# A change to a kernel

A Trainium2 kernel in raw Bass for eight cores. Each change is traced through the code before it is run; then its result is given, and at the end why.

## The inputs

The reference program's inputs, by name, type and shape, before any split over the cores:

~~~text
L0_attn_x: float32 [4, 4096, 1024]
L0_attn_A_ssm: float32 [1024, 16]
L0_attn_B_ssm: float32 [1024, 16]
L0_attn_C_ssm: float32 [1024, 16]
L0_attn_D_ssm: float32 [1024]
L0_attn_scale1: float32 [1024]
L0_attn_scale2: float32 [1024]
L0_attn_w1: float32 [1024, 4096]
L0_attn_b1: float32 [4096]
L0_attn_w2: float32 [4096, 1024]
L0_attn_b2: float32 [1024]
L0_ffn_g_shared: float32 [1024]
L0_ffn_W1_s: float32 [2, 1024, 4096]
L0_ffn_b1_s: float32 [2, 4096]
L0_ffn_W2_s: float32 [2, 4096, 1024]
L0_ffn_b2_s: float32 [2, 1024]
L0_ffn_g_routed: float32 [1024]
L0_ffn_W1_r: float32 [8, 1024, 4096]
L0_ffn_b1_r: float32 [8, 4096]
L0_ffn_W2_r: float32 [8, 4096, 1024]
L0_ffn_b2_r: float32 [8, 1024]
L0_ffn_centroids: float32 [1024, 8]
~~~

## The kernel

This version passes the check below. Parts that the changes do not touch are left out, as marked.

~~~python
import contextlib
import numpy as np
import ml_dtypes
import concourse.bass as bass
import concourse.mybir as mybir
from concourse.bass_utils import run_bass_kernel_spmd
F32 = mybir.dt.float32
BF16 = mybir.dt.bfloat16
AF = mybir.ActivationFunctionType
ALU = mybir.AluOpType
AX = mybir.AxisListType
D = 1024
G = 8
NS = 16
HID = 4096
NH = HID // 128
NER, NES = 8, 2
EPS_LN = 1e-5
EPS_RMS = 1e-6
EPS_FFN = 1.1920929e-7
TT = 512
NCORES = 8
U32 = mybir.dt.uint32
SLOTS = (4, 4, 4, 4, 4, 4, 3, 3, 2, 2, 2, 2, 1, 1, 1)
NI = len(SLOTS)
T0 = [sum(SLOTS[:i]) for i in range(NI + 1)]
NPT = T0[NI]
BT = 512
NSLOT = 8
NCH = 16
BATCH, SEQ = 4, 4096
CL = 16
CB = 64
NG4 = 32
def build_program(NT=4):
    TC = NT * TT
    NC = TC // CL
    NTG = TC // 128
    nc = bass.Bass("TRN2", target_bir_lowering=False)
    dr = {}
    def din(name, shape, dt=F32):
        dr[name] = nc.dram_tensor(name, list(shape), dt, kind="ExternalInput")
    din("x", (TC, D))
    din("xp", (TC, D))
    din("W1a", (NCH * 128, 2048))
    din("W2a", (NCH * 128, 2048))
    din("W1s", (NES * NCH * 128, 2048))
    din("W2s", (NES * NCH * 128, 2048))
    din("W1r", (NER * NCH * 128, 2048))
    din("W2r", (NER * NCH * 128, 2048))
    din("A_c", (128, 2048))
    din("B_c", (128, 2048))
    din("C_c", (128, 2048))
    din("A_t", (128, 128))
    din("B_t", (128, 128))
    din("C_t", (128, 128))
    din("s1_c", (128, 128))
    din("D_c", (128, 128))
    din("DTC", (128, 20))
    din("SHIFT", (128, CL * 128))
    din("SAMEQ", (128, 128))
    din("SAMEJ", (128, 128))
    din("SAMEJB", (128, 128), BF16)
    din("s2_r", (128, G))
    din("gs_r", (128, G))
    din("gr_r", (128, G))
    din("b1a_r", (128, NH))
    din("b1s_r", (128, NES * NH))
    din("b1r_t", (NER * 128, NH))
    din("b2r", (NER, D))
    din("b2a0", (128, D))
    din("b2s0", (128, D))
    din("b2s1", (128, D))
    din("cent_r", (128, G * NER))
    din("IDENT", (128, 128))
    din("ONESBF", (128, 128), BF16)
    din("IDENTB", (128, 128), BF16)
    din("TRI", (128, 128), BF16)
    din("IOTAS", (128, 96))
    out_h = nc.dram_tensor("out", [TC, D], F32, kind="ExternalOutput")
    z_d = nc.dram_tensor("z_d", [TC, D], F32, kind="Internal")
    xs_d = nc.dram_tensor("xs_d", [NPT * 128, D], BF16, kind="Internal")
    y_d = nc.dram_tensor("y_d", [NPT * 128, D], F32, kind="Internal")
    es = contextlib.ExitStack()
    with es:
        def sbt(name, shape, dt=F32):
            return es.enter_context(nc.sbuf_tensor(name, list(shape), dt))
        def sem(name):
            return es.enter_context(nc.semaphore(name))
        XB = sbt("XB", (128, 2 * G * TC))
        BIG = XB[:, 0:G * TC]
        XR = XB[:, G * TC:2 * G * TC]
        MXS = sbt("MXS", (128, 8192))
        SCR = sbt("SCR", (128, 9536))
        COEF = sbt("COEF", (128, 320))
        BIA = sbt("BIA", (128, (1 + NES) * NH))
        B1T = sbt("B1T", (128, 2 * NH))
        B2ROW = sbt("B2ROW", (128, D))
        CENT = sbt("CENT", (128, G * NER))
        IOT = sbt("IOT", (128, 96))
        IDE = sbt("IDE", (128, 128))
        IDB = sbt("IDB", (128, 128), BF16)
        TRI = sbt("TRIB", (128, 128), BF16)
        ONE = sbt("ONE", (128, 128), BF16)
        CONSTV = sbt("CONSTV", (128, 16))
        ps = [es.enter_context(nc.psum_tensor(f"ps{i}", [128, TT], F32))
              for i in range(8)]
        ld_ssm = sem("ld_ssm")
        ld_const = sem("ld_const")
        ld_x = [sem(f"ld_x{i}") for i in range(4)]
        st_z = [sem(f"st_z{i}") for i in range(4)]
        ld_zx = sem("ld_zx")
        ld_b2a = sem("ld_b2a")
        ld_ring = [sem(f"ld_ring{i}") for i in range(NSLOT)]
        ld_b2s = sem("ld_b2s")
        zero_xs = sem("zero_xs")
        put_xs = sem("put_xs")
        ld_xs = sem("ld_xs")
        ld_b1 = [sem("ld_b1_0"), sem("ld_b1_1")]
        ld_b2 = sem("ld_b2")
        st_y = [sem(f"st_y{i}") for i in range(4)]
        ld_y = [sem("ld_y0"), sem("ld_y1")]
        st_out = sem("st_out")
        dve_done = sem("dve_done")
        AT = {}
        act_set = sem("act_set")
        act_tc = sem("act_tc")
        act_sq = sem("act_sq")
        act_st = sem("act_st")
        act_norm = sem("act_norm")
        act_tw = sem("act_tw")
        act_z = sem("act_z")
        act_inv = sem("act_inv")
        act_mb = sem("act_mb")
        act_x = sem("act_x")
        act_st4 = sem("act_st4")
        act_acc = sem("act_acc")
        act_sig = sem("act_sig")
        act_u = sem("act_u")
        act_r = sem("act_r")
        pe_tc = sem("pe_tc")
        pe_sum = sem("pe_sum")
        pe_sq = sem("pe_sq")
        pe_v = sem("pe_v")
        pe_y = sem("pe_y")
        pe_zs = sem("pe_zs")
        pe_mt = sem("pe_mt")
        pe_xt = sem("pe_xt")
        pe_lg = sem("pe_lg")
        pe_cs = sem("pe_cs")
        pe_ut = sem("pe_ut")
        pe_rk = sem("pe_rk")
        pe_u1 = sem("pe_u1")
        pe_u2 = sem("pe_u2")
        pe_tr = sem("pe_tr")
        pe_r1 = sem("pe_r1")
        pe_r2 = sem("pe_r2")
        block = es.enter_context(nc.Block())
        CONSTS = (0.0, 1.0, -0.5, -1.0, EPS_LN, EPS_RMS, EPS_FFN)
        for i, val in enumerate(CONSTS):
            nc.const_aps.register(F32, float(val), CONSTV[:, i:i + 1])
        Vc = MXS[:, 0:2048]
        Tc = MXS[:, 2048:4096]
        Wc = MXS[:, 4096:6144]
        Ac = SCR[:, 0:2048]
        Bc = SCR[:, 2048:4096]
        Cc = SCR[:, 4096:6144]
        (S1C, DC, At, Bt, Ct, T1, T2) = [
            SCR[:, 6144 + 128 * i:6272 + 128 * i] for i in range(7)]
        SHIFT = MXS[:, 6144:8192]
        SAMEQ = SCR[:, 7288:7416]
        SAMEJ = SCR[:, 7416:7544]
        SAMEJB = SCR[:, 7544:7608].bitcast(BF16)
        DTN = SCR[:, 7608:7624]
        DTP = SCR[:, 7624:7625]
        J15 = SCR[:, 7625:7626]
        IS15 = SCR[:, 7626:7627]
        dA16 = SCR[:, 7640:7768]
        KV = SCR[:, 7768:7896]
        (MU, VAR_, VE_, RS_, QV_, NT2) = [
            SCR[:, 7896 + 256 * i:8152 + 256 * i] for i in range(6)]
        AAc = B2ROW[:, 0:256]
        ABc = B2ROW[:, 256:512]
        RR = B2ROW[:, 512:640]
        INV = B2ROW[:, 640:768]
        MS = B2ROW[:, 768:896]
        XBc = XB[:, :].rearrange("p (c g) -> p c g", g=128)
        XRc = XR.rearrange("p (c g) -> p c g", g=128)
        mbf = BIG[:, 0:8192].bitcast(BF16)
        ZER = SCR[:, 8192:9216]
        def sqx(i):
            o = 6144 + (i % 2) * 1024
            return MXS[:, o:o + 1024].bitcast(BF16).rearrange(
                "p (c g) -> p c g", g=32)
        def Te(g):
            o = (g % 16) * 128
            return SCR[:, o:o + 128]
        def We(g):
            o = 6144 + (g % 16) * 128
            return MXS[:, o:o + 128]
        def Ve(g):
            o = 4096 + (g % 8) * 128
            return SCR[:, o:o + 128]
        def Sb(g):
            o = 2048 + (g % 8) * 256
            return SCR[:, o:o + 256]
        def sqz(k):
            o = 5120 + (k % 2) * 256
            return SCR[:, o:o + 256].bitcast(BF16)
        def z4(k):
            return XRc[:, :, 4 * k:4 * k + 4]
        def chunks(h, q, c0, c1):
            o = h * G * TC + c0 * 128
            return XB[q * 16:(q + 1) * 16, o:o + (c1 - c0) * 128].rearrange(
                "p (c g) -> p c g", g=128)
        def rows(t, q, c0, c1):
            return t[c0 * CL:c1 * CL, q * 128:(q + 1) * 128].rearrange(
                "(c j) g -> j c g", j=CL)
        xn_bf = MXS[:, :].bitcast(BF16)
        xn_v = xn_bf.rearrange("p (dg t) -> p dg t", t=TC)
        def cv8(i):
            return COEF[:, 280 + i * G:280 + (i + 1) * G]
        MVB = 8192 + 1208
        R8 = [SCR[:, 8192 + 128 * i:8192 + 128 * (i + 1)] for i in range(7)]
        LG, SG, M1, M2, EX, TQ, CU = R8
        MB = SCR[:, 9088:9152].bitcast(BF16)
        MV = SCR[:, 9152:9184]
        ST6 = SCR[:, 9184:9208]
        C16 = [SCR[:, 9208 + 16 * i:9208 + 16 * (i + 1)] for i in range(16)]
        (VE, RS, NT_, QV, I4, AA, AB, S1, SB, G1, G2, DN, PF, P1F, P2F,
         SM) = C16
        P1U = P1F.bitcast(U32)
        P2U = P2F.bitcast(U32)
        CS8 = SCR[:, 9464:9472]
        NB8 = SCR[:, 9472:9480]
        CB8 = SCR[:, 9480:9488]
        BS8 = SCR[:, 9488:9496]
        EID = SCR[:, 9496:9511]
        IDX = COEF[:, 0:NI * NCH].bitcast(U32)
        BIX = COEF[:, 240:255].bitcast(U32)
        EIX = COEF[:, 255:270].bitcast(U32)
        IO8 = IOT[:, 0:8]
        CI = IOT[:, 23:39]
        SIZE = IOT[:, 40:55]
        BASE = IOT[:, 55:70]
        TIE = IOT[:, 70:78]
        K128 = IOT[:, 78:94]
        def g3(ap, e=8):
            return ap.rearrange("p (g e) -> p g e", e=e)
        def over_e(col, e=8):
            return col.unsqueeze(2).broadcast_to(
                [col.shape[0], col.shape[1], e])
        def over_g(row, g):
            return row.unsqueeze(1).broadcast_to(
                [row.shape[0], g, row.shape[1]])
        OH = XR[:, 14336:14456]
        SW = XR[:, 14456:14576]
        SC_ = XR[:, 14576:14696]
        RST = XR[:, 14696:14816]
        LO15 = XR[:, 14816:14831]
        PA = XR[:, 14848:15088]
        PB = XR[:, 15088:15328]
        PC = XR[:, 15328:15568]
        uh_all = XR[:, 0:8192].bitcast(BF16)
        uh_all = XR[:, 0:8192].bitcast(BF16)
        hR = XR[:, 0:8192].bitcast(BF16)
        hF = XR[:, 0:4096].bitcast(BF16)
        hS = XR[:, 8192:12288].bitcast(BF16)
        xs_sb = XR[:, 12288:14336].bitcast(BF16)
        B2T = XR[:, 12288:13312]
        XT = [XR[:, 8192:9216], XR[:, 9216:10240]]
        ZX = XR[:, 4096:12288]
        xgT = [XR[:, 14336:16384].bitcast(BF16),
               XR[:, 10240:12288].bitcast(BF16)]
        ygat = [[XR[:, (2 * a + b) * 1024:(2 * a + b + 1) * 1024]
                 for b in range(2)] for a in range(2)]
        MEAN = MV.rearrange("p (g c) -> p g c", c=2)[:, :, 0]
        VAR = MV.rearrange("p (g c) -> p g c", c=2)[:, :, 1]
        def uh(tg):
            return uh_all[:, tg * 1024:(tg + 1) * 1024]
        def acc(tg, dmh=None):
            if dmh is None:
                return BIG[:, tg * 1024:(tg + 1) * 1024]
            return BIG[:, tg * 1024 + dmh * 512:tg * 1024 + (dmh + 1) * 512]
        def ystage(s_):
            return XR[:, 8192 + s_ * 512:8192 + (s_ + 1) * 512]
        def ring(j):
            o = (j % NSLOT) * 1024
            return SCR[:, o:o + 1024].bitcast(BF16)
        def ps_bf(i):
            return ps[i][:, :].bitcast(BF16)
        NF = 8
        NU = NF + NES * 8
        NSSM = 13
        NCONST = 11
        DC_N = 40
        @block.vector
        def _(vector):
            n = [0]
            def done(ins, *key):
                ins.then_inc(dve_done, 1)
                n[0] += 1
                if key:
                    AT[key] = n[0]
            def own():
                vector.wait_ge(dve_done, n[0])
            def tt_(out, a, c, op, *key):
                own()
                done(vector.tensor_tensor(out, a, c, op), *key)
            def ts_(out, a, s1, s2, op0, op1, *key):
                own()
                done(vector.tensor_scalar(out, a, s1, s2, op0, op1), *key)
            def stt_(out, a, s, c, op0, op1, *key):
                own()
                done(vector.scalar_tensor_tensor(out, a, s, c, op0, op1),
                     *key)
# ... lines 317 to 347 left out
            for sb in range(4):
# ... lines 349 to 358 left out
                done(vector.reduce_sum(
                    va, ps[b0 + 1][:, :].rearrange("p (c g) -> p c g", g=8),
                    AX.X), "sums", sb)
                ts_(mu, mu, 1.0 / D, None, ALU.mult, ALU.bypass)
                tt_(nt, mu, mu, ALU.mult)
                stt_(va, va, 1.0 / D, nt, ALU.mult, ALU.subtract)
                ts_(ve, va, EPS_LN, None, ALU.add, ALU.bypass, "ve0", sb)
                own()
                done(vector.reciprocal(qv, ve))
# ... lines 368 to 384 left out
            def expand_v(k):
                if k >= 2:
                    vector.wait_ge(pe_v, k - 1)
                o = 4096 + (k % 2) * 512
                done(vector.tensor_tensor(
                    SCR[:, o:o + 512].rearrange("p (g q n) -> p g q n",
                                                q=G, n=NS),
                    gn3(Vc)[:, 4 * k:4 * k + 4, :].unsqueeze(2)
                    .broadcast_to([128, 4, G, NS]),
                    SAMEQ.rearrange("p (q n) -> p q n", n=NS).unsqueeze(1)
                    .broadcast_to([128, 4, G, NS]), ALU.mult), "ve", k)
            def add_y(k):
                vector.wait_ge(pe_y, k + 1)
                done(vector.tensor_tensor(
                    z4(k), z4(k), over_e(RR, 4), ALU.mult))
                own()
                done(vector.tensor_tensor(
                    z4(k), z4(k),
                    ps[4 + k % 3][:, :].rearrange("p (g c) -> p c g", g=4),
                    ALU.add), "z", k)
# ... lines 405 to 428 left out
            for blk in range(17):
                if blk < 16:
                    for c in range(8 * blk, 8 * blk + 2):
                        done(vector.tensor_scalar(
                            mbf[:, c * 128:(c + 1) * 128], XRc[:, c, :],
                            INV[:, c:c + 1], None, ALU.mult, ALU.bypass),
                            "mb", blk)
                if blk > 0:
# ... lines 437 to 491 left out
            done(vector.tensor_copy(CS8, ps[6][:, 0:8]), "cs")
            ts_(VE, VAR, EPS_LN, None, ALU.add, ALU.bypass, "ve")
            own()
            done(vector.reciprocal(QV, VE))
# ... lines 496 to 502 left out
            stt_(AB, MEAN, -1.0, AA, ALU.mult, ALU.mult)
            ts_(S1, RS, 1.0, None, ALU.add, ALU.bypass)
            stt_(SB, MEAN, -1.0, RS, ALU.mult, ALU.mult, "coef4")
            own()
# ... lines 507 to 539 left out
            vector.wait_ge(act_sig, 1)
            ts_(SG, SG, 1.0, None, ALU.add, ALU.bypass)
            own()
            done(vector.reciprocal(SG, SG))
# ... lines 544 to 577 left out
            for i, size in enumerate(SLOTS):
# ... lines 579 to 586 left out
                done(vector.max(TQ[:, 8:16], TQ[:, 0:8]))
                ts_(oh, TQ[:, 0:8], TQ[:, 8:9], None, ALU.is_equal,
                    ALU.bypass)
                stt_(NB8, oh, -float(size), NB8, ALU.mult, ALU.add)
# ... lines 591 to 607 left out
            done(vector.reduce_sum(EID, g3(SW), AX.X))
            stt_(IDX.rearrange("p (b c) -> p b c", c=NCH), over_e(EID, NCH),
                 float(NCH * 128), over_g(CI, NI), ALU.mult, ALU.add)
            ts_(BIX, EID, 128.0, CI[:, 0:1], ALU.mult, ALU.add)
            own()
# ... lines 613 to 637 left out
            def xg_evac(i):
                for tt in range(SLOTS[i]):
                    vector.wait_ge(pe_tr, T0[i] + tt + 1)
                    bank = (4 if i == 0 else 4 - 4 * ((i - 1) % 2)) + tt
                    done(vector.tensor_tensor(
                        xgT[i % 2].rearrange("p (dg t) -> p dg t", t=BT)
                        [:, :, tt * 128:(tt + 1) * 128],
                        ps_bf(bank).rearrange("p (dg t) -> p dg t", t=128),
                        over_e(cv8(4), 128), ALU.mult), "xg", i, tt)
# ... lines 647 to 670 left out
        def _(scalar):
# ... lines 672 to 696 left out
            for sb in range(4):
                c0 = sb * CB
                scalar.wait_ge(ld_x[sb], 128)
                for s_ in range(4):
                    i = 4 * sb + s_
# ... lines 702 to 724 left out
            def expand_tw(b):
# ... lines 726 to 732 left out
                o = (8 * b % 16) * 128
                for src, dst in ((Tc, SCR[:, o:o + 1024]),
                                 (Wc, MXS[:, 6144 + o:7168 + o])):
                    for q in range(G):
                        scalar.activation(
                            dst.rearrange(
                                "p (g q i) -> p g q i", q=G, i=CL)
                            [:, :, q, :],
                            src.rearrange("p (i g) -> p g i", g=128)
                            [:, 8 * b:8 * b + 8, :],
                            AF.Copy, scale=SAMEQ[:, q * CL:q * CL + 1]
                            ).then_inc(act_tw, 1)
            def square_z(k):
                scalar.wait_ge(dve_done, AT[("z", k)])
                if k >= 2:
                    scalar.wait_ge(pe_zs, k - 1)
                scalar.activation(
                    sqz(k).rearrange("p (c g) -> p c g", g=4), z4(k),
                    AF.Square).then_inc(act_z, 1)
# ... lines 752 to 837 left out
        def _(tensor):
# ... lines 839 to 846 left out
            for sb in range(4):
                c0 = sb * CB
                b0 = 2 * (sb % 2)
                tensor.wait_ge(ld_x[sb], 128)
                if sb >= 2:
                    tensor.wait_ge(dve_done, AT[("sums", sb - 2)])
# ... lines 853 to 867 left out
            def to_states(k):
                tensor.wait_ge(dve_done, AT[("ve", k)])
                if k >= 2:
                    tensor.wait_ge(dve_done, AT[("scan", k - 2)])
                for gi in range(4):
                    g = 4 * k + gi
                    ins = tensor.matmul(
                        ps[2 * (k % 2) + gi // 2][:, (gi % 2) * 256:
                                                  (gi % 2 + 1) * 256],
                        Ve(g), XBc[:, :, g], start=True, stop=True)
                ins.then_inc(pe_v, 1)
            def sum_squares(k):
                tensor.wait_ge(act_z, k + 1)
                tensor.matmul(ps[7][:, :], SAMEJB, sqz(k), start=(k == 0),
                              stop=(k == NG4 - 1)).then_inc(pe_zs, 1)
# ... lines 883 to 914 left out
                        ps_bf(4 + blk % 4)[:, c * 128:(c + 1) * 128],
                        mbf[:, (8 * blk + c) * 128:(8 * blk + c + 1) * 128],
                        IDB[:, :])
                ins.then_inc(pe_mt, 1)
            def unit(u):
                hid = hF if u < NF else hS
                for kind in range(2):
                    j = u * 4 + kind
                    tensor.wait_ge(ld_ring[j % NSLOT], 16 * (j // NSLOT + 1))
                    w1c = ring(j)
                    for hs in range(2):
                        for tq in range(NT):
                            l = (kind * 2 + hs) * NT + tq
                            k = u * 16 + l
                            if k >= 4:
                                tensor.wait_ge(act_u, k - 3)
                            if kind == 0 and hs == 0 and u == 0:
                                tensor.wait_ge(dve_done,
                                               AT[("mT", tq * 4 + 3)])
                            if kind == 0 and hs == 0 and u == NF:
                                tensor.wait_ge(dve_done,
                                               AT[("xnT", tq * 4 + 3)])
                            last = None
                            for dg in range(G):
                                last = tensor.matmul(
                                    ps[l % 4][:, :],
                                    w1c[:, dg * 256 + hs * 128:
                                        dg * 256 + (hs + 1) * 128],
                                    xn_bf[:, dg * TC + tq * TT:
                                          dg * TC + (tq + 1) * TT],
                                    start=(dg == 0), stop=(dg == G - 1))
                            last.then_inc(pe_u1, 1)
                if u == NF:
                    tensor.wait_ge(dve_done, AT[("mb",)])
                    tensor.matmul(ps[4][:, 0:128], TRI[:, :], MB,
                                  start=True, stop=True)
                    tensor.matmul(ps[5][:, 0:128], ONE[:, :], MB,
                                  start=True, stop=True).then_inc(pe_rk, 1)
                    tensor.wait_ge(dve_done, AT[("rank",)])
                for dmh in range(2):
                    j = u * 4 + 2 + dmh
                    tensor.wait_ge(ld_ring[j % NSLOT], 16 * (j // NSLOT + 1))
                    w2c = ring(j)
                    for tg in range(NTG):
                        k = u * 32 + dmh * 16 + tg
                        if dmh == 0 and tg % 4 == 0:
                            tensor.wait_ge(act_u, u * 16 + 12 + tg // 4 + 1)
                        if k >= 4:
                            tensor.wait_ge(dve_done, AT[("u2", k - 4)])
                        last = None
                        for hsub in range(4):
                            last = tensor.matmul(
                                ps[4 + k % 4][:, :],
                                hid[:, hsub * TC + tg * 128:
                                    hsub * TC + (tg + 1) * 128],
                                w2c[:, hsub * 512:(hsub + 1) * 512],
                                start=(hsub == 0), stop=(hsub == 3))
                        last.then_inc(pe_u2, 1)
            for u in range(NF):
                unit(u)
            tensor.wait_ge(dve_done, AT[("ones32",)])
            tensor.wait_ge(act_u, NF * 16)
            last = None
            for dg in range(G):
                last = tensor.matmul(ps[6][:, 0:8], EX,
                                     CENT[:, dg * 8:(dg + 1) * 8],
                                     start=(dg == 0), stop=(dg == G - 1))
            last.then_inc(pe_cs, 1)
            def logits(tg):
                tensor.wait_ge(act_x, 2 * tg + 2)
                if tg >= 2:
                    tensor.wait_ge(dve_done, AT[("lgraw", tg - 2)])
                last = None
                for dg in range(G):
                    last = tensor.matmul(
                        ps[4 + tg % 2][:, 0:8],
                        XT[tg % 2][:, dg * 128:(dg + 1) * 128],
                        CENT[:, dg * 8:(dg + 1) * 8],
                        start=(dg == 0), stop=(dg == G - 1))
                last.then_inc(pe_lg, 1)
            for tg in range(NTG):
                b0 = (tg % 2) * 2
                if tg >= 2:
                    tensor.wait_ge(act_x, 2 * (tg - 1))
                for dg in range(G):
                    ins = tensor.transpose(
                        ps[b0 + dg // 4][:, (dg % 4) * 128:
                                         (dg % 4 + 1) * 128],
                        acc(tg)[:, dg * 128:(dg + 1) * 128], IDE[:, :])
                ins.then_inc(pe_xt, 1)
                if tg > 0:
                    logits(tg - 1)
            logits(NTG - 1)
            for tg in range(NTG):
                tensor.wait_ge(dve_done, AT[("uh", tg)])
                if tg >= 2:
                    tensor.wait_ge(dve_done, AT[("xnT", tg - 2)])
                else:
                    tensor.wait_ge(dve_done, AT[("cs",)])
                for dg in range(G):
                    ins = tensor.transpose(
                        ps_bf(6 + tg % 2)[:, dg * 128:(dg + 1) * 128],
                        uh(tg)[:, dg * 128:(dg + 1) * 128], IDB[:, :])
                ins.then_inc(pe_ut, 1)
            for u in range(NF, NU):
                unit(u)
            def transposes(i, bank):
                tensor.wait_ge(ld_xs, 16 * (i + 1))
                for tt in range(SLOTS[i]):
                    for dg in range(G):
                        ins = tensor.transpose(
                            ps_bf(bank + tt)[:, dg * 128:(dg + 1) * 128],
                            xs_sb[:, tt * 1024 + dg * 128:
                                  tt * 1024 + (dg + 1) * 128], IDB[:, :])
                    ins.then_inc(pe_tr, 1)
            tensor.wait_ge(dve_done, AT[("u2", NU * 32 - 1)])
            tensor.wait_ge(act_u, NU * 16)
            transposes(0, 4)
            for i in range(NI):
                base = 4 * (i % 2)
                other = 4 - base
                j0 = NU * 4 + i * 32
                tensor.wait_ge(dve_done, AT[("xg", i, SLOTS[i] - 1)])
                if i > 0:
                    tensor.wait_ge(dve_done, AT[("y", i - 1, 0)])
                for hc in range(NCH):
                    j = j0 + hc
                    tensor.wait_ge(ld_ring[j % NSLOT], 16 * (j // NSLOT + 1))
                    w1c = ring(j)
                    for hs in range(2):
                        hsub = hc * 2 + hs
                        if hsub >= 4:
                            tensor.wait_ge(act_r, i * NH + hsub - 3)
                        last = None
                        for dg in range(G):
                            last = tensor.matmul(
                                ps[base + hsub % 4][:, 0:128 * SLOTS[i]],
                                w1c[:, dg * 256 + hs * 128:
                                    dg * 256 + (hs + 1) * 128],
                                xgT[i % 2][:, dg * BT:
                                           dg * BT + 128 * SLOTS[i]],
                                start=(dg == 0), stop=(dg == G - 1))
                        last.then_inc(pe_r1, 1)
                    if hc == 11 and i + 1 < NI:
                        if i > 0:
                            tensor.wait_ge(dve_done, AT[("y", i - 1, 1)])
                        transposes(i + 1, other)
                if i + 1 < NI:
                    tensor.wait_ge(dve_done, AT[("xg", i + 1, SLOTS[i + 1] - 1)])
                elif i > 0:
                    tensor.wait_ge(dve_done, AT[("y", i - 1, 1)])
                for dmh in range(2):
                    bank = other if dmh == 0 else base
                    if dmh == 1:
                        tensor.wait_ge(act_r, (i + 1) * NH)
                    for h4 in range(8):
                        j = j0 + NCH + dmh * 8 + h4
                        tensor.wait_ge(ld_ring[j % NSLOT],
                                       16 * (j // NSLOT + 1))
                        w2c = ring(j)
                        last = None
                        for hq in range(4):
                            hsub = h4 * 4 + hq
                            if dmh == 0:
                                tensor.wait_ge(act_r, i * NH + hsub + 1)
                            for tt in range(SLOTS[i]):
                                last = tensor.matmul(
                                    ps[bank + tt][:, :],
                                    hR[:, hsub * BT + tt * 128:
                                       hsub * BT + (tt + 1) * 128],
                                    w2c[:, hq * 512:(hq + 1) * 512],
                                    start=(hsub == 0), stop=(hsub == NH - 1))
                        last.then_inc(pe_r2, 1)
        @block.gpsimd
        def _(gpsimd):
            gpsimd.wait_ge(pe_zs, NG4)
            def freed(j):
                if j < NU * 4:
                    u, kind = j // 4, j % 4
                    if kind < 2:
                        gpsimd.wait_ge(pe_u1, u * 16 + (kind + 1) * 8)
                    else:
                        gpsimd.wait_ge(pe_u2, u * 32 + (kind - 1) * 16)
                else:
                    i, kind = (j - NU * 4) // 32, (j - NU * 4) % 32
                    if kind < NCH:
                        gpsimd.wait_ge(pe_r1, i * NH + (kind + 1) * 2)
                    else:
                        gpsimd.wait_ge(pe_r2, i * 16 + kind - NCH + 1)
            def put_rows():
                gpsimd.wait_ge(dve_done, AT[("idx",)])
                gpsimd.wait_ge(zero_xs, 16 * NPT)
                for tg in range(NTG):
                    for pu in (P1U, P2U):
                        gpsimd.indirect_dma_start(
                            out=xs_d[:, :],
                            out_offset=bass.IndirectOffsetOnAxis(
                                ap=pu[:, tg:tg + 1], axis=0),
                            in_=uh(tg), in_offset=None
                            ).then_inc(put_xs, 16)
            for u in range(NU):
                e, c = u // 8, u % 8
                for kind in range(4):
                    j = u * 4 + kind
                    if j >= NSLOT:
                        freed(j - NSLOT)
                    ch = c * 2 + kind if kind < 2 else (kind - 2) * 8 + c
                    if u < NF:
                        src = dr["W1a" if kind < 2 else "W2a"]
                    else:
                        src = dr["W1s" if kind < 2 else "W2s"]
                        ch += (e - 1) * NCH
                    gpsimd.dma_start(out=ring(j),
                                     in_=src[ch * 128:(ch + 1) * 128, :]
                                     ).then_inc(ld_ring[j % NSLOT], 16)
                if u == NF + 2:
                    put_rows()
            for i in range(NI):
                j0 = NU * 4 + i * 32
                if i >= 2:
                    gpsimd.wait_ge(act_r, (i - 1) * NH)
                gpsimd.indirect_dma_start(
                    out=B1T[:, (i % 2) * NH:(i % 2 + 1) * NH],
                    out_offset=None, in_=dr["b1r_t"][:, :],
                    in_offset=bass.IndirectOffsetOnAxis(
                        ap=BIX[:, i:i + 1], axis=0)
                    ).then_inc(ld_b1[i % 2], 16)
                for hc in range(NCH):
                    j = j0 + hc
                    freed(j - NSLOT)
                    gpsimd.indirect_dma_start(
                        out=ring(j), out_offset=None, in_=dr["W1r"][:, :],
                        in_offset=bass.IndirectOffsetOnAxis(
                            ap=IDX[:, i * NCH + hc:i * NCH + hc + 1], axis=0)
                        ).then_inc(ld_ring[j % NSLOT], 16)
                if i == 0:
                    gpsimd.wait_ge(dve_done, AT[("acc0", NTG - 1)])
                else:
                    gpsimd.wait_ge(dve_done, AT[("y", i - 1, 1)])
                gpsimd.indirect_dma_start(
                    out=B2ROW[:, :], out_offset=None, in_=dr["b2r"][:, :],
                    in_offset=bass.IndirectOffsetOnAxis(
                        ap=EIX[:, i:i + 1], axis=0)
                    ).then_inc(ld_b2, 16)
                for kk in range(NCH):
                    j = j0 + NCH + kk
                    freed(j - NSLOT)
                    gpsimd.indirect_dma_start(
                        out=ring(j), out_offset=None, in_=dr["W2r"][:, :],
                        in_offset=bass.IndirectOffsetOnAxis(
                            ap=IDX[:, i * NCH + kk:i * NCH + kk + 1], axis=0)
                        ).then_inc(ld_ring[j % NSLOT], 16)
            for s_ in range(4):
                gpsimd.wait_ge(st_y[s_], 16 * ((2 * NPT + 3 - s_) // 4))
            for tg in range(NTG):
                if tg >= 2:
                    gpsimd.wait_ge(dve_done, AT[("out", tg - 2)])
                for kk, pu in enumerate((P1U, P2U)):
                    gpsimd.indirect_dma_start(
                        out=ygat[tg % 2][kk], out_offset=None,
                        in_=y_d[:, :],
                        in_offset=bass.IndirectOffsetOnAxis(
                            ap=pu[:, tg:tg + 1], axis=0)
                        ).then_inc(ld_y[tg % 2], 16)
        @block.sync
        def _(sync):
            def put_y(i):
                for dmh in range(2):
                    for tt in range(SLOTS[i]):
                        k = 2 * T0[i] + dmh * SLOTS[i] + tt
                        r0 = (T0[i] + tt) * 128
                        sync.wait_ge(dve_done, AT[("y", i, dmh)]
                                     - SLOTS[i] + 1 + tt)
                        sync.dma_start(
                            out=y_d[r0:r0 + 128, dmh * 512:(dmh + 1) * 512],
                            in_=ystage(k % 4)).then_inc(st_y[k % 4], 16)
            for dst, src in [
                    (Ac, dr["A_c"][:, :]),
                    (Bc, dr["B_c"][:, :]),
                    (Cc, dr["C_c"][:, :]),
                    (At, dr["A_t"][:, :]),
                    (Bt, dr["B_t"][:, :]),
                    (Ct, dr["C_t"][:, :]),
                    (S1C, dr["s1_c"][:, :]),
                    (DC, dr["D_c"][:, :]),
                    (SCR[:, 7608:7628], dr["DTC"][:, :]),
                    (SHIFT, dr["SHIFT"][:, :]),
                    (SAMEQ, dr["SAMEQ"][:, :]),
                    (SAMEJ, dr["SAMEJ"][:, :]),
                    (SAMEJB, dr["SAMEJB"][:, :])]:
                sync.dma_start(out=dst, in_=src).then_inc(ld_ssm, 16)
            for sb in range(4):
                src = dr["xp" if sb < 2 else "x"]
                lo = (sb % 2) * CB
                for q in range(G):
                    sync.dma_start(
                        out=chunks(sb // 2, q, lo, lo + CB),
                        in_=rows(src, q, lo, lo + CB)).then_inc(ld_x[sb], 16)
            for dst, src in [
                    (IDE[:, :], dr["IDENT"][:, :]),
                    (IDB[:, :], dr["IDENTB"][:, :]),
                    (TRI[:, :], dr["TRI"][:, :]),
                    (IOT[:, :], dr["IOTAS"][:, :]),
                    (CENT[:, :], dr["cent_r"][:, :]),
                    (ONE[:, :], dr["ONESBF"][:, :]),
                    (cv8(1), dr["s2_r"][:, :]),
                    (cv8(3), dr["gs_r"][:, :]),
                    (cv8(4), dr["gr_r"][:, :]),
                    (BIA[:, 0:NH], dr["b1a_r"][:, :]),
                    (BIA[:, NH:(1 + NES) * NH], dr["b1s_r"][:, :])]:
                sync.dma_start(out=dst, in_=src).then_inc(ld_const, 16)
            sync.wait_ge(dve_done, AT[("z", NG4 - 1)])
            for b in range(4):
                for q in range(G):
                    sync.dma_start(
                        out=rows(z_d, q, 32 * b, 32 * b + 32),
                        in_=chunks(1, q, 32 * b, 32 * b + 32)
                        ).then_inc(st_z[b], 16)
            sync.wait_ge(dve_done, AT[("mT", 15)])
            sync.dma_start(out=B2ROW[:, :], in_=dr["b2a0"][:, :]
                           ).then_inc(ld_b2a, 16)
            for b in range(4):
                sync.wait_ge(st_z[b], 128)
            for b in range(4):
                if b > 0:
                    sync.wait_ge(dve_done, AT[("zx", b + 1)])
                for t, src in ((0, z_d), (1, dr["x"])):
                    sync.dma_start(
                        out=ZX[:, t * 4096:(t + 1) * 4096].rearrange(
                            "p (t d) -> p t d", d=D),
                        in_=src[b * 512:(b + 1) * 512, :].rearrange(
                            "(t p) d -> p t d", p=128)
                        ).then_inc(ld_zx, 16)
                if b == 0:
                    sync.wait_ge(dve_done, AT[("zeros",)])
                    for i in range(NPT):
                        sync.dma_start(
                            out=xs_d[i * 128:(i + 1) * 128, :],
                            in_=ZER[:, 0:512].bitcast(BF16)
                            ).then_inc(zero_xs, 16)
            sync.wait_ge(dve_done, AT[("u2", 31)])
            sync.wait_ge(dve_done, AT[("zx", 5)])
            sync.dma_start(out=B2ROW[:, :], in_=dr["b2s0"][:, :]
                           ).then_inc(ld_b2s, 16)
            sync.dma_start(out=B2T, in_=dr["b2s1"][:, :]
                           ).then_inc(ld_b2s, 16)
            sync.wait_ge(put_xs, 2 * NTG * 16)
            for i in range(NI):
                if i > 0:
                    sync.wait_ge(pe_tr, T0[i])
                else:
                    sync.wait_ge(dve_done, AT[("b2sum",)])
                sync.dma_start(
                    out=xs_sb[:, 0:SLOTS[i] * D].rearrange(
                        "p (t d) -> p t d", d=D),
                    in_=xs_d[T0[i] * 128:T0[i + 1] * 128, :].rearrange(
                        "(t p) d -> p t d", p=128)).then_inc(ld_xs, 16)
                if i > 0:
                    put_y(i - 1)
            put_y(NI - 1)
            sync.wait_ge(st_out, 16 * NTG)
        return nc
def _prep_shared(inp):
    f32 = np.float32
    r = {}
    rs = lambda a: np.ascontiguousarray(a)
    A = np.asarray(inp["L0_attn_A_ssm"], f32)
    B = np.asarray(inp["L0_attn_B_ssm"], f32)
    C = np.asarray(inp["L0_attn_C_ssm"], f32)
    rep = lambda M: rs(np.repeat(M.reshape(G, 128 * NS), CL, axis=0))
    tra = lambda M: rs(M.reshape(G, 128, NS).transpose(0, 2, 1)
                       .reshape(128, 128))
    vecc = lambda v: rs(np.repeat(np.asarray(v, f32).reshape(G, 128), CL,
                                  axis=0))
    r["A_c"], r["B_c"], r["C_c"] = rep(A), rep(B), rep(C)
    r["A_t"], r["B_t"], r["C_t"] = tra(A), tra(B), tra(C)
    r["s1_c"] = vecc(inp["L0_attn_scale1"])
    r["D_c"] = vecc(inp["L0_attn_D_ssm"])
    vec8 = lambda v: rs(np.asarray(v, f32).reshape(G, 128).T)
    r["s2_r"] = vec8(inp["L0_attn_scale2"])
    r["gs_r"] = vec8(inp["L0_ffn_g_shared"])
    r["gr_r"] = vec8(inp["L0_ffn_g_routed"])
    r["b1a_r"] = rs(np.asarray(inp["L0_attn_b1"], f32).reshape(NH, 128).T)
    r["b1s_r"] = rs(np.asarray(inp["L0_ffn_b1_s"], f32)
                    .reshape(NES, NH, 128).transpose(2, 0, 1)
                    .reshape(128, NES * NH))
    r["b1r_t"] = rs(np.asarray(inp["L0_ffn_b1_r"], f32)
                    .reshape(NER, NH, 128).transpose(0, 2, 1)
                    .reshape(NER * 128, NH))
    r["b2r"] = np.asarray(inp["L0_ffn_b2_r"], f32)
    b2s = np.asarray(inp["L0_ffn_b2_s"], f32)
    r["b2s0"] = rs(np.broadcast_to(b2s[0:1], (128, D)))
    r["b2s1"] = rs(np.broadcast_to(b2s[1:2], (128, D)))
    r["b2a0"] = rs(np.broadcast_to(np.asarray(inp["L0_attn_b2"], f32)[None, :],
                                   (128, D)))
    r["cent_r"] = rs(np.asarray(inp["L0_ffn_centroids"], f32)
                     .reshape(G, 128, NER).transpose(1, 0, 2)
                     .reshape(128, G * NER))
    lay1 = lambda a: rs(np.asarray(a, f32).reshape(-1, G, 128, NCH, 256)
                        .transpose(0, 3, 2, 1, 4).reshape(-1, 2048))
    lay2 = lambda a: rs(np.asarray(a, f32).reshape(-1, 8, 4, 128, 2, 512)
                        .transpose(0, 4, 1, 3, 2, 5).reshape(-1, 2048))
    r["W1a"] = lay1(inp["L0_attn_w1"])
    r["W2a"] = lay2(inp["L0_attn_w2"])
    r["W1s"] = lay1(inp["L0_ffn_W1_s"])
    r["W2s"] = lay2(inp["L0_ffn_W2_s"])
    r["W1r"] = lay1(inp["L0_ffn_W1_r"])
    r["W2r"] = lay2(inp["L0_ffn_W2_r"])
    r["IDENTB"] = np.eye(128, dtype=f32).astype(ml_dtypes.bfloat16)
    r["TRI"] = np.triu(np.ones((128, 128), f32), 1).astype(ml_dtypes.bfloat16)
    io = np.zeros((128, 96), f32)
    io[:, 0:8] = np.arange(8)
    io[:, 23:39] = np.arange(16)[None, :] * 128 + np.arange(128)[:, None]
    io[:, 40:55] = 128 * np.array(SLOTS)
    io[:, 55:70] = 128 * np.array(T0[:NI])
    io[:, 70:78] = -np.arange(8) / 1024.0
    io[:, 78:94] = 128 * np.arange(16)
    r["IOTAS"] = io
    r["IDENT"] = np.eye(128, dtype=f32)
    r["ONESBF"] = np.ones((128, 128), dtype=ml_dtypes.bfloat16)
    import math as _m
    dt = np.exp(np.linspace(_m.log(0.001), _m.log(0.1), NS)).astype(f32)
    j = np.arange(128) % CL
    q = np.arange(128) // CL
# ... lines 1339 to 1344 left out
    i = np.arange(CL)
    r["SHIFT"] = rs(((q[:, None, None] == q[None, None, :])
                     & (j[:, None, None] == j[None, None, :] + CL - 1
                        - i[None, :, None]))
                    .astype(f32).reshape(128, CL * 128))
    r["SAMEQ"] = (q[:, None] == q[None, :]).astype(f32)
    r["SAMEJ"] = (j[:, None] == j[None, :]).astype(f32)
    r["SAMEJB"] = r["SAMEJ"].astype(ml_dtypes.bfloat16)
    return r
def kernel(**inputs):
    TC = 2048
    NT = TC // TT
# ... lines 1357 to 1368 left out
    outs = [res.results[c]["out"] for c in range(NCORES)]
    return np.concatenate(outs, axis=0).reshape(BATCH, SEQ, D)
~~~

## The check

Each version is built for the chip and then run in the instruction-level simulator with its race detector on. The run must end, and the outputs must be finite and agree with the reference within bounds. A version can fail by a data race, a semaphore race, a deadlock, NaN or inf, wrong values, a read of memory that it has not written, or a refusal by the build. The simulator fills memory that was never written with NaN and refuses most reads of bytes that still belong to an earlier tile. The race detector takes semaphore waits and drains, with what follows from them, as order. Queue order serves between TensorE's matmuls and transposes, except in the row-tile case below; on another engine it does not order a compute instruction's write after an earlier compute instruction's read, whatever the distance. It also counts as data races, when nothing orders them, two engines on one PSUM bank and 32-partition quadrant, reads included; two matmuls from different row tiles of one tiling mode into one bank and quadrant; and two Pool instructions in which different Q7 cores both read or both write the same 16 partitions, the cores being counted from each operand's start partition. A wait on an engine's compute instruction covers its earlier compute instructions. Most reads of SBUF or PSUM bytes last written under another tensor's name are refused, padding included.

## Change 1, to the kernel above

~~~diff
--- before.py
+++ after.py
@@ -80,6 +80,10 @@
     out_h = nc.dram_tensor("out", [TC, D], F32, kind="ExternalOutput")
     z_d = nc.dram_tensor("z_d", [TC, D], F32, kind="Internal")
     xs_d = nc.dram_tensor("xs_d", [NPT * 128, D], BF16, kind="Internal")
+    W1b = nc.dram_tensor("W1b", [NER * NCH * 128, 2048], BF16,
+                         kind="Internal")
+    W2b = nc.dram_tensor("W2b", [NER * NCH * 128, 2048], BF16,
+                         kind="Internal")
     y_d = nc.dram_tensor("y_d", [NPT * 128, D], F32, kind="Internal")
     es = contextlib.ExitStack()
     with es:
@@ -114,6 +118,7 @@
         ld_ring = [sem(f"ld_ring{i}") for i in range(NSLOT)]
         ld_b2s = sem("ld_b2s")
         zero_xs = sem("zero_xs")
+        copy_w = [sem(f"copy_w{i}") for i in range(6)]
         put_xs = sem("put_xs")
         ld_xs = sem("ld_xs")
         ld_b1 = [sem("ld_b1_0"), sem("ld_b1_1")]
@@ -1087,6 +1092,22 @@
                         last.then_inc(pe_r2, 1)
         @block.gpsimd
         def _(gpsimd):
+            ncopy = [0]
+            def copies(n):
+                for _ in range(n):
+                    k = ncopy[0]
+                    if k == 256:
+                        return
+                    if k >= 6:
+                        gpsimd.wait_ge(copy_w[k % 6], 16 * (k // 6))
+                    r0 = k // 2 * 128
+                    dst, src = ((W1b, "W1r"), (W2b, "W2r"))[k % 2]
+                    gpsimd.dma_start(
+                        out=dst[r0:r0 + 128, :],
+                        in_=dr[src][r0:r0 + 128, :]).then_inc(copy_w[k % 6], 16)
+                    ncopy[0] += 1
+            gpsimd.wait_ge(ld_x[3], 128)
+            copies(80)
             gpsimd.wait_ge(pe_zs, NG4)
             def freed(j):
                 if j < NU * 4:
@@ -1127,8 +1148,11 @@
                     gpsimd.dma_start(out=ring(j),
                                      in_=src[ch * 128:(ch + 1) * 128, :]
                                      ).then_inc(ld_ring[j % NSLOT], 16)
+                    copies(2)
                 if u == NF + 2:
                     put_rows()
+            for k in range(6):
+                gpsimd.wait_ge(copy_w[k], 16 * ((256 + 5 - k) // 6))
             for i in range(NI):
                 j0 = NU * 4 + i * 32
                 if i >= 2:
@@ -1143,7 +1167,7 @@
                     j = j0 + hc
                     freed(j - NSLOT)
                     gpsimd.indirect_dma_start(
-                        out=ring(j), out_offset=None, in_=dr["W1r"][:, :],
+                        out=ring(j), out_offset=None, in_=W1b[:, :],
                         in_offset=bass.IndirectOffsetOnAxis(
                             ap=IDX[:, i * NCH + hc:i * NCH + hc + 1], axis=0)
                         ).then_inc(ld_ring[j % NSLOT], 16)
@@ -1160,7 +1184,7 @@
                     j = j0 + NCH + kk
                     freed(j - NSLOT)
                     gpsimd.indirect_dma_start(
-                        out=ring(j), out_offset=None, in_=dr["W2r"][:, :],
+                        out=ring(j), out_offset=None, in_=W2b[:, :],
                         in_offset=bass.IndirectOffsetOnAxis(
                             ap=IDX[:, i * NCH + kk:i * NCH + kk + 1], axis=0)
                         ).then_inc(ld_ring[j % NSLOT], 16)
~~~

### Trace

1. The diff, hunk by hunk.
 - Hunk 1: two Internal DRAM tensors, `W1b` and `W2b`, each `[NER * NCH * 128, 2048]` = [16384, 2048] BF16.
 - Hunk 2: six semaphores, `copy_w[0..5]`.
 - Hunk 3: `copies(n)` on the gpsimd queue, a DRAM to DRAM copy of 128 rows from `W1r` or `W2r` (F32) to `W1b` or `W2b` (BF16). A wait on `ld_x[3]` and `copies(80)` precede the old `pe_zs` wait.
 - Hunk 4: `copies(2)` after each ring load of the dense units; then six waits ahead of the routed loop.
 - Hunks 5 and 6: the indirect ring loads read `W1b` and `W2b` in place of `dr["W1r"]` and `dr["W2r"]`.

2. Names and counts. Does `W1b` clash with an existing tensor? The inputs printed are `W1a`, `W1s`, `W1r` and the `W2` set, so both names are new. Semaphores: the printed list runs to about 70 names, counting `ld_ring` as 8 and `st_y` as 4. Six more stay far below the 256 that the Trainium skill's overview gives. The new tensors are in HBM, 64 MiB each, and take no SBUF.

3. Is the copy legal for its queue? `gpsimd.dma_start(out=dst[r0:r0 + 128, :], in_=dr[src][r0:r0 + 128, :])` goes from F32 to BF16. The Trainium skill's DMA page ties a cast during DMA to the GpSimd path, and this one is issued there. Both sides have shape [128, 2048]. The slowest dim is 128 on each side and rows are contiguous, so descriptors are few and long. The existing ring loads cast F32 into BF16 on the same queue. Shape and dtype close here.

4. Do the copies cover every row? `r0 = k // 2 * 128`, and `k % 2` picks the tensor. k=0 writes W1b rows 0 to 127, and k=1 the same rows of W2b. k=101 gives r0 = 50*128 = 6400 in W2b. k=254 and k=255 give r0 = 127*128 = 16256, ending at 16384. So 256 copies cover both tensors exactly, without overlap.

5. Are 256 copies actually issued? `copies(80)` issues k = 0 to 79. The loop has NU = NF + NES * 8 = 8 + 16 = 24 units of four chunks, 96 calls of `copies(2)`, up to 192 more. 80 + 192 = 272, and `if k == 256: return` stops the count. The remaining 176 need 88 calls, so the last issue comes at chunk 87, which is u = 21, kind 3. All are issued before the routed loop. `ncopy` is a list, so the nested function updates it.

6. The per-slot waits: can a wait be met by another copy's increments? k=6 waits `copy_w[0]` for 16*1, and only k=0 has been issued on that semaphore. k=100 uses `copy_w[4]` and waits 16*16 = 256; copies 4, 10, ..., 94 are 16 of them. k=255 uses `copy_w[3]` and waits 16*42 = 672; copies 3, ..., 249 are 42. Each wait asks for every increment issued so far on its semaphore, so at most one copy is in flight per semaphore. The DMA page warns against sharing a semaphore between two DMAs in flight; that does not arise.

7. The final waits: `16 * ((256 + 5 - k) // 6)`. For k=0: 261//6 = 43, matching 0, 6, ..., 252. For k=3: 258//6 = 43, matching 3, ..., 255. For k=4: 257//6 = 42, matching 4, ..., 250. For k=5: 256//6 = 42, matching 5, ..., 251. Every threshold equals the total, so none is unreachable and none passes early.

8. Is there a read of unwritten or racing DRAM? The indirect loads of `W1b` and `W2b` sit in `for i in range(NI)`, on the same gpsimd queue after all six waits. The DMA page says that the full count means all data has landed. The largest row is 7*2048 + 15*128 + 127 = 16383, inside the tensor. IDX values come partly from lines left out, but those are unchanged and the row counts of `W1b` and `W1r` are equal. No other printed code touches either tensor.

9. Could the first wait hang? `gpsimd.wait_ge(ld_x[3], 128)`: sync issues eight DMAs for sb=3, each adding 16, with no wait ahead of them in the printed sync code. 8 * 16 = 128 is reached. Scalar and tensor wait on the same value, and the printed code never clears it. The semaphore is monotone, so an extra waiter is harmless.

10. Could delaying gpsimd close a cycle? The copy waits depend only on earlier copies, whose sources are external inputs. No other engine's progress is needed, so `pe_zs` and `freed(j)` are delayed at most. The order of the ring loads among themselves is unchanged. `put_rows()` still sits after unit NF + 2, with its own waits on `idx` and `zero_xs`.

11. Do the early copies need the protection of `pe_zs`? That wait guards SBUF ring slots in SCR, which hold `Ac`, `Te` and other SSM data. The early copies name only DRAM, and the first `ring(0)` load still follows the `pe_zs` wait. No SBUF access moves ahead of it.

12. Queue pressure: up to six copies may be in flight beside ring loads. The Trainium skill's hang page warns of too many descriptors for the SBUF carveout on the Pool queue. 128 long rows per copy, with six at most outstanding, is a modest load; the exact descriptor capacity is not stated, which leaves a small risk.

13. Values: previously F32 weights were cast to BF16 on the way into the ring. Now the same cast happens once into DRAM and the ring receives a plain BF16 copy. Each ring row is still 2048 BF16 elements, so the matmul operands keep their dtype and layout and should be the same rounded numbers.

14. Weighing: no fault followed from any step. The riskiest new access is the first indirect read of `W1b`, at i=0, hc=0. It is closed by `gpsimd.wait_ge(copy_w[k], 16 * ((256 + 5 - k) // 6))` for all six semaphores. The remaining doubt is the builder's handling of a casting DRAM to DRAM copy and the descriptor capacity. The forecast is a pass.

Verdict before the run: it passes the check (chance of passing: 88 in 100).

### Result

The version passed the check. It also gave the right result on a Trainium2 chip.

## Why change 1 passed

A near version failed with a semaphore race:

~~~text
SemaphoreRace: Pool (I-23833) waits for semaphore $122 copy_w >= 16, which can be met by Pool (I-23827) (incremented it to 16) and also by Pool (I-23832) (incremented it to 96): on hardware the wait may pass after either.
~~~

From that version to this one:

~~~diff
--- before.py
+++ after.py
@@ -119,5 +119,5 @@
         ld_b2s = sem("ld_b2s")
         zero_xs = sem("zero_xs")
-        copy_w = sem("copy_w")
+        copy_w = [sem(f"copy_w{i}") for i in range(6)]
         put_xs = sem("put_xs")
         ld_xs = sem("ld_xs")
@@ -1100,10 +1100,10 @@
                         return
                     if k >= 6:
-                        gpsimd.wait_ge(copy_w, 16 * (k - 5))
+                        gpsimd.wait_ge(copy_w[k % 6], 16 * (k // 6))
                     r0 = k // 2 * 128
                     dst, src = ((W1b, "W1r"), (W2b, "W2r"))[k % 2]
                     gpsimd.dma_start(
                         out=dst[r0:r0 + 128, :],
-                        in_=dr[src][r0:r0 + 128, :]).then_inc(copy_w, 16)
+                        in_=dr[src][r0:r0 + 128, :]).then_inc(copy_w[k % 6], 16)
                     ncopy[0] += 1
             gpsimd.wait_ge(ld_x[3], 128)
@@ -1152,5 +1152,6 @@
                 if u == NF + 2:
                     put_rows()
-            gpsimd.wait_ge(copy_w, 16 * 256)
+            for k in range(6):
+                gpsimd.wait_ge(copy_w[k], 16 * ((256 + 5 - k) // 6))
             for i in range(NI):
                 j0 = NU * 4 + i * 32
~~~

The easiest place to break was the throttle on the weight copies, which keeps six DMAs in flight. The near version counted all of them on one semaphore: at k=6 it waited for `16 * (k - 5)` = 16, meant as "copy 0 has landed". Six copies had been issued by then, for 6 × 16 = 96, and the message gives both ends: one increment to 16, one to 96. Any copy's increments could meet that wait.

The rule comes from the message, and the Trainium skill's DMA page agrees: copies in flight together finish independently, so a shared count below the total issued does not say which one landed.

The passing version uses `copy_w[k % 6]` with `16 * (k // 6)`. When copy k is about to issue, exactly k // 6 earlier copies have used that semaphore, so the wait asks for every increment outstanding on it; at k=6 only copy 0 counts there. Each semaphore therefore has at most one copy in flight.

The last waits, `16 * ((256 + 5 - k) // 6)`, ask for 43 copies on k = 0 to 3 and 42 on k = 4 and 5: 172 + 84 = 256. They stand before the indirect reads of `W1b` and `W2b`. The near version's final wait, `16 * 256`, also asked for everything, so its reported fault lies in the throttle. Its effect on a chip: not run.

The trace in hindsight. The forecast was right. Step 6 decided it: each wait "asks for every increment issued so far on its semaphore", which is what the near version lacked. Step 7 closed the reads of the copied weights; it shows four of the six totals, and the two left out, k=1 and k=2, are also 43.



The pass settles step 14's first doubt for this kernel: the build accepts the casting DRAM to DRAM copy. The chip's right result also settles step 12's descriptor doubt for six copies in flight, though not the ring's capacity, which the step left unstated. Step 8 took the index values from lines partly left out, and step 3's "few and long" descriptors was a guess.

To carry over. When a change keeps several DMAs in flight behind a counted wait, check that each wait asks for every increment issued so far on its semaphore, except any that is ordered after the increments the wait counts; rotating as many semaphores as copies in flight achieves this here.
